# Graph network layer with max and sum aggregation over edges

A Trainium2 kernel in raw Bass, and a series of changes to it. Each change is traced through the code, then its result is given.

The first edge phase runs 52 chunks in 13 rounds of `RING` = 4; most rows of a chunk are gathered into `rows`, and the rest are built on TensorE by one-hot matmuls. For those, VectorE writes shifted source indices in `stage`, TensorE transposes them into `src_ps` in `bank[6]` in `spread_src`, VectorE compares them with `node_wide` in `hots`, and `make_rows` multiplies the result with the bf16 `parts`. In rounds 0 to 11 an extra block per round is built the same way, through `src_psx` and a quarter of the nodes per chunk (`hots_x`, `quarter_x`, `add_x`). `turn1` transposes the rows, `scan1` takes the running maximum within a segment, and ScalarE copies the result out to DRAM; a second phase forms sums in a similar way. The engines are ordered only by counting semaphores such as `staged`, `spread`, `hot_src_ready` and `hotx_ready`.

## The inputs

The reference program's inputs, by name, type and shape:

~~~text
x: float32 [3125, 128]
src: int32 [53125]
dst: int32 [53125]
edge_attr_128: float32 [53125, 128]
L0_gnn_W_fs: float32 [128, 64]
L0_gnn_b_fs: float32 [64]
L0_gnn_W_gn: float32 [128, 128]
L0_gnn_b_gn: float32 [128]
L0_gnn_W_gin: float32 [64, 128]
L0_gnn_b_gin: float32 [128]
L1_gnn_u: float32 [16, 128]
L1_gnn_W1: float32 [128, 512]
L1_gnn_b1: float32 [128]
L1_gnn_W2: float32 [128, 384]
L1_gnn_b2: float32 [128]
~~~

## The kernel

This version passes the check below. Parts that the changes do not touch are left out, as marked.

~~~python
import concourse.bass as bass
from concourse import mybir
from contextlib import ExitStack
N_NODES, N_EDGES, F, FE = 3125, 53125, 128, 64
P = 128
NT = -(-N_NODES // P)
NPAD = NT * P
TG = 4
GROUPS = [range(t, min(t + TG, NT)) for t in range(0, NT, TG)]
NG = len(GROUPS)
AHEAD = 2
LAG = 3
CH = 512
TPC = CH // P
RING = 4
RING2 = 8
NCH = -(-N_EDGES // (CH * RING2)) * RING2
EPAD = NCH * CH
HALF = EPAD // 2
NCH1 = NCH // 2
EC = EPAD // P
TPG = TPC - 1
NSPLIT = 3
QUARTERS = [range(NT * n // RING, NT * (n + 1) // RING) for n in range(RING)]
NHOT = NCH // RING - 1
HC = EC // NCH1
PAIR = 2
XTRA = NCH1 // RING - 1
XK = 1
XJ = TPG - 1
EPS = 1e-5
DST_PAD = NPAD
WARM_UP = (36, 24)
MID = 2048
SKIP = 1 << 17
def gnn_program(nc, x, src1, src_hot1, src2, src_hot2, dst, edge_t, w_fs, b_fs, w_gn, b_gn, w_gin, b_gin, u, w1_t, b1,
# ... lines 37 to 39 left out
    ALU = mybir.AluOpType
    ACT = mybir.ActivationFunctionType
    with ExitStack() as ctx:
        def sb(name, shape, dt=fp32):
            return ctx.enter_context(nc.sbuf_tensor(name, shape, dt))
        def sem(name):
            return ctx.enter_context(nc.semaphore(name))
        def sems(name, n):
            return [sem(f"{name}{i}") for i in range(n)]
        p_tab = nc.dram_tensor("p_tab", (NPAD, FE), fp32).ap()
        b_tab = nc.dram_tensor("b_tab", (NPAD, F), fp32).ap()
        same_dram = nc.dram_tensor("same_dram", (1, EPAD), u8).ap()
        max_rows = nc.dram_tensor("max_rows", (HALF, 2 * FE), fp32).ap()
        seed_rows = nc.dram_tensor("seed_rows", (EPAD, F), fp32).ap()
        sum_rows = nc.dram_tensor("sum_rows", (EPAD, F), fp32).ap()
# ... lines 55 to 103 left out
        same_row = sb("same_row", [P, EC], u8)
        same2 = sb("same2", [P, EPAD], u8)
        sizes = [2 * NT * NSPLIT * FE, 2 * 2 * NT * 2 * P, 4 * NT * FE, 2 * NT * P]
        ends = [sum(sizes[:n + 1]) for n in range(len(sizes))]
        parts, hot_src, rest, hot_x = (same2[:, e - n:e].bitcast(dt)
                                       for e, n, dt in zip(ends, sizes, (bf16, bf16, fp32, bf16)))
        hot_x = hot_x.rearrange("p (t e) -> p t e", t=NT)
        parts = parts.rearrange("p (t c) -> p t c", t=NT)
        hot_src = hot_src.rearrange("p (k t h e) -> p k t h e", k=2, t=NT, h=2)
        rest = rest.rearrange("p (t f) -> p t f", t=NT)
        src_i = sb("src_i", [P, NCH1, 2], i32)
        src_m = sb("src_m", [P, 2, 2], fp16)
        row_parts = sb("row_parts", [P, 2, NSPLIT, 2, FE], bf16)
        row_parts2 = row_parts[:, 0, :, :, :].rearrange("p s h f -> p s (h f)")
        src_x = sb("src_x", [P, XTRA], i32)
        src_mx = sb("src_mx", [P, 1], fp16)
        x_low = sb("x_low", [P, FE])
        src_i2 = sb("src_i2", [P, NHOT], i32)
        src_m2 = sb("src_m2", [P, 1], fp16)
        hot_lo = sb("hot_lo", [P, 2, HC // PAIR, P, PAIR], bf16)
        hot_hi = sb("hot_hi", [P, 2, HC // PAIR, NT, PAIR], bf16)
        ones = sb("ones", [P, P])
        upto = sb("upto", [P, NT])
        before = sb("before", [P, NT])
        seg_begin = sb("seg_begin", [P, NT])
        seg_end = sb("seg_end", [P, NT])
        seg_count = sb("seg_count", [P, NT])
        empty = sb("empty", [P, NT])
        filled = sb("filled", [P, NT])
# ... lines 133 to 143 left out
        rows = sb("rows", [P, RING2, TPC, F])
        edges = sb("edges", [P, RING, CH])
        dst_now, dst_before, dst_hi_i, dst_lo_i = (edges[:, k, 0:EC].bitcast(i32) for k in range(RING))
        seeds = sb("seeds", [P, RING, TPC, F])
        zeros = seeds[:, 0:2, :, :].rearrange("p k r f -> p (k r f)")
        fill = sb("fill", [P, 2, CH])
        msg = sb("msg", [P, 2, CH])
        scan = sb("scan", [P, 2, CH])
        back = sb("back", [P, RING, CH])
        ps = [ctx.enter_context(nc.psum_tensor(f"ps{i}", [P, 2 * CH], fp32)) for i in range(4)]
        bank = [ps[i // 2][:, (i % 2) * CH:(i % 2 + 1) * CH] for i in range(8)]
        hist = bank[4][:, 0:NT]
        seg_ps = bank[4][:, 2 * P:2 * P + 2 * NT]
        row_psx = bank[7][:, 0:NSPLIT * FE]
        src_psx = bank[6][:, P:P + P // 2].bitcast(fp16)
        bias_ps = bank[5][:, 0:2 * F]
        src_ps2 = bank[6][:, 0:P // 2].bitcast(fp16)
        row_ps2 = bank[7][:, 0:NSPLIT * F]
        row_ps = bank[5][:, 0:2 * NSPLIT * FE]
        src_ps = bank[6][:, 0:P].bitcast(fp16).rearrange("p (h e) -> p h e", h=2)
        x_loaded = sems("x_loaded", NG)
        w0_loaded = sem("w0_loaded")
        w12_loaded = sem("w12_loaded")
        dst_loaded = sem("dst_loaded")
        mid_loaded = sem("mid_loaded")
# ... lines 169 to 200 left out
        node_wide_ready = sem("node_wide_ready")
        idents_ready = sem("idents_ready")
        src_loaded = sem("src_loaded")
        hi_made = sem("hi_made")
        rest_made = sem("rest_made")
        mid_made = sem("mid_made")
        parts_ready = sem("parts_ready")
        staged = sem("staged")
        spread = sem("spread")
        hot_src_ready = sem("hot_src_ready")
        row_made = sem("row_made")
        staged_x = sem("staged_x")
        hotx_ready = sem("hotx_ready")
        quarterx_done = sem("quarterx_done")
        x_half = sem("x_half")
        x_summed = sem("x_summed")
        row_split = sem("row_split")
        b_hi_made = sem("b_hi_made")
        b_rest_made = sem("b_rest_made")
        b_mid_made = sem("b_mid_made")
        b_parts_ready = sem("b_parts_ready")
        staged2 = sem("staged2")
        spread2 = sem("spread2")
        hot2_ready = sem("hot2_ready")
        quarter_done = sem("quarter_done")
# ... lines 226 to 273 left out
        def gathers1(k, n):
            return (2 * TPG - 1) * n + 1 if k == XK else 2 * TPG * n
        def gathers2(k):
            return (TPC - 1, int(k == 0)) if k % RING == 0 else (TPC, 0)
        @block.sync
        def _(sp):
            x_v = x.rearrange("(t p) f -> p t f", p=P)
            def load_row(to, row, done):
                sp.dma_start(to, row.unsqueeze(0).to_broadcast([P, to.shape[-1]])).then_inc(done, 16)
            for q, g in enumerate(GROUPS):
                sp.dma_start(xs[:, g.start:g.stop, :], x_v[:, g.start:g.stop, :]).then_inc(x_loaded[q], 16)
# ... lines 285 to 289 left out
                if q == 1:
                    sp.dma_start(w0[:, 0:FE], w_fs).then_inc(w0_loaded, 16)
                    load_row(bias_p[:, :], b_fs, w0_loaded)
                    sp.dma_start(w0[:, FE:], w_gn).then_inc(w0_loaded, 16)
            sp.dma_start(src_i[:, :, :].rearrange("p g h -> p (g h)"), src_hot1).then_inc(src_loaded, 16)
            sp.dma_start(src_i2[:, :], src_hot2).then_inc(src_loaded, 16)
            sp.dma_start(src_x[:, :], src1.rearrange("(i k) p c -> k c p i", k=RING)[XK, 2 * XJ + 1, :, 1:],
                         allow_slow_non_contiguous=True).then_inc(src_loaded, 16)
            seed_blocks = seed_rows.rearrange("(g p r) f -> g p (r f)", p=P, r=2 * TPC)
            def feed1(i, k):
                g = RING * i + k
                if not isinstance(i, int):
                    sp.wait_ge(got1[k], 16 * gathers1(k, i))
                sp.dma_start(pick[:, k, 0:2 * TPG], src1[bass.ds(g, 1), :, :].rearrange("o p c -> (o p) c")
                             ).then_inc(pick1_loaded[k], 16)
            def zero1(i, k):
                g = RING * i + k
                sp.dma_start(seed_blocks[bass.ds(g, 1), :, :].rearrange("o p c -> (o p) c"), zeros[:, :]
                             ).then_inc(zeroed, 16)
# ... lines 309 to 313 left out
            for q, g in enumerate(GROUPS):
                sp.wait_ge(p_relued, q + 1)
                sp.dma_start(p_v[:, g.start:g.stop, :], p_out[:, g.start:g.stop, :]).then_inc(p_stored, 16)
            sp.dma_start(mid_i[:, :], dst[0:1, HALF:HALF + 1].to_broadcast([P, 1])).then_inc(mid_loaded, 16)
            load_row(bias_g2[:, 0, :], b_gn, w12_loaded)
            load_row(bias_g2[:, 1, :], b_gin, w12_loaded)
# ... lines 320 to 337 left out
            for k in range(RING):
                sp.wait_ge(stored1[k], 16 * (NCH1 // RING))
            sp.dma_start(carry[:, :], max_rows[HALF - 1:HALF, 0:FE].to_broadcast([P, FE])).then_inc(carry_loaded, 16)
            b_v = b_tab.rearrange("(t p) f -> p t f", p=P)
            sp.wait_ge(row_made, NCH1)
            sp.wait_ge(quarterx_done, RING * XTRA)
            piece = EPAD // NG // P * P
            for q, g in enumerate(GROUPS):
                e0, e1 = q * piece, (q + 1) * piece if q + 1 < NG else EPAD
                sp.wait_ge(agg_got[q], 16 * len(g))
                sp.dma_start(same2[:, e0:e1], same_dram[0:1, e0:e1].to_broadcast([P, e1 - e0])).then_inc(same2_loaded, 16)
                sp.wait_ge(b_ready, q + 1)
                sp.dma_start(b_v[:, g.start:g.stop, :], ab[:, g.start:g.stop, F:2 * F]).then_inc(b_stored, 16)
            seed_chunks = seed_rows.rearrange("(c p r) f -> c p (r f)", p=P, r=TPC)
            def pick2(i, k):
                c = RING2 * i + k
                if not isinstance(i, int):
                    each, more = gathers2(k)
                    sp.wait_ge(got2[k], 16 * (each * i + more))
                elif k < RING:
                    sp.wait_ge(got1[k], 16 * gathers1(k, NCH1 // RING))
                sp.dma_start(pick[:, k, 0:TPC], src2[bass.ds(c, 1), :, :].rearrange("o p c -> (o p) c")
                             ).then_inc(pick2_loaded[k], 16)
# ... lines 361 to 476 left out
        def _(act):
            def norm_std(q, phase):
                n, g = phase * NG + q, GROUPS[q]
                act.wait_ge(var_done, n + 1)
                nc.scalar.activation(std[:, g.start:g.stop], mv[:, g.start:g.stop, 1], ACT.Sqrt,
                                     bias=eps[:, 0:1]).then_inc(std_done, 1)
            def relu_ht(q, phase):
                n, g = phase * NG + q, GROUPS[q]
                act.wait_ge(ht_made, n + 1)
                nc.scalar.activation(ht[:, g.start:g.stop, :].rearrange("p t f -> p (t f)"),
                                     bank[n % 2][:, 0:len(g) * P], ACT.Relu).then_inc(ht_ready, 1)
            act.wait_ge(dve_consts, 1)
            nc.scalar.activation(std[:, 0:1], eps[:, 0:1], ACT.Sqrt).then_inc(act_warm, 1)
# ... lines 490 to 504 left out
            def store1(i, k):
                g = RING * i + k
                act.wait_ge(back1, g + 1)
                if not (isinstance(i, int) and i == 0):
                    act.wait_ge(stored1[k], 16 * i)
                nc.scalar.copy(back[:, k, :], bank[2 + k % 2]).then_inc(copied1, 1)
                act.wait_ge(copied1, g + 1)
                act.dma_start(max_chunks[bass.ds(g, 1), :, :].rearrange("o p c -> (o p) c"), back[:, k, :]
                              ).then_inc(stored1[k], 16)
            def split_row(i, k):
                g = RING * i + k
                act.wait_ge(row_made, g + 1)
                if not (isinstance(i, int) and g < 2):
                    act.wait_ge(rows_t, g - 1)
                nc.scalar.copy(row_parts[:, k % 2, :, :, :],
                               row_ps.rearrange("p (h s f) -> p s h f", h=2, s=NSPLIT)).then_inc(row_split, 1)
# ... lines 521 to 532 left out
            def copy_agg1(q):
                m = len(GROUPS[q])
                act.wait_ge(agg1_turned, q + 1)
                if q >= 2:
                    act.wait_ge(gin_done, q - 1)
                nc.scalar.copy(agg1_t[:, q % 2, 0:m, :].rearrange("p t f -> p (t f)"), bank[2][0:FE, 0:m * P]
                               ).then_inc(agg1_t_ready, 1)
# ... lines 540 to 542 left out
            for q, g in enumerate(GROUPS):
# ... lines 544 to 547 left out
                nc.scalar.copy(ab[:, g.start:g.stop, F:2 * F],
                               bank[6][:, 0:len(g) * F].rearrange("p (t f) -> p t f", f=F)).then_inc(b_ready, 1)
                if q + AHEAD < NG:
                    norm_std(q + AHEAD, 1)
            sum_chunks = sum_rows.rearrange("(c p r) f -> c p (r f)", p=P, r=TPC)
            def relu2(i, k):
                c = RING2 * i + k
                act.wait_ge(pre_ready, c + 1)
                nc.scalar.activation(msg[:, k % 2, :], msg[:, k % 2, :], ACT.Relu).then_inc(relued, 1)
            def store2(i, k):
                c, k4 = RING2 * i + k, k % RING
                act.wait_ge(back2, c + 1)
                if not (isinstance(i, int) and c < RING):
                    act.wait_ge(stored2[k4], 32 * i + 16 * (k // RING))
                nc.scalar.copy(back[:, k4, :], bank[4 + k % 2]).then_inc(copied2, 1)
                act.wait_ge(copied2, c + 1)
                act.dma_start(sum_chunks[bass.ds(c, 1), :, :].rearrange("o p c -> (o p) c"), back[:, k4, :]
                              ).then_inc(stored2[k4], 16)
            def split_row2(i, k):
                pe_rows = 2 * i + k // RING
                act.wait_ge(quarter_done, RING * (pe_rows + 1))
                if not (isinstance(i, int) and i == 0):
                    act.wait_ge(summed, RING * pe_rows + 1)
                nc.scalar.copy(row_parts2.rearrange("p s f -> p (s f)"), row_ps2).then_inc(row2_split, 1)
            def finish2(i, k, last=False):
                if k % RING == RING - 1 and not (last and k >= RING):
                    split_row2(i, k)
                relu2(i, k)
                if not (isinstance(i, int) and i == 0 and k == 0):
                    store2(i if k else i - 1, (k - 1) % RING2)
# ... lines 578 to 581 left out
            for q, g in enumerate(GROUPS):
                act.wait_ge(b_rest_made, q + 1)
                nc.scalar.copy(b_parts[:, g.start:g.stop, F:2 * F], h[:, q % 2, 0:len(g), :]).then_inc(b_mid_made, 1)
            for k in range(RING2):
                finish2(0, k)
# ... lines 587 to 600 left out
        def _(dve):
# ... lines 602 to 604 left out
            dve.wait_ge(iota_ready, 1)
            nc.vector.tensor_scalar(node_m[:, :], node_i[:, :], MID, None, ALU.subtract).then_inc(node_m_ready, 1)
            def norm_stats(q, phase):
                n, g = phase * NG + q, GROUPS[q]
                for t in g:
                    last = nc.vector.bn_stats(stats[:, t, :], xs[:, t, :])
                last.then_inc(stats_done, 1)
                dve.wait_ge(stats_done, n + 1)
                for t in g:
                    last = nc.vector.bn_aggr(mv[:, t, :], stats[:, t, :])
                last.then_inc(var_done, 1)
# ... lines 616 to 624 left out
            def make_p(q):
# ... lines 626 to 628 left out
                nc.vector.tensor_tensor(p_out[:, g.start:g.stop, :],
                                        bank[2 + q % LAG][:, 0:m * FE].rearrange("p (t f) -> p t f", f=FE),
                                        bias_p[:, :].unsqueeze(1).to_broadcast([P, m, FE]), ALU.add).then_inc(p_pre, 1)
                dve.wait_ge(p_pre, q + 1)
                nc.vector.tensor_scalar_max(p_out[:, g.start:g.stop, :], p_out[:, g.start:g.stop, :], 0.0
# ... lines 634 to 657 left out
            nc.vector.tensor_copy(ident_h[:, :], ident[:, :]).then_inc(idents_ready, 1)
            def stage(i, k):
                g = RING * i + k
                if not (isinstance(i, int) and g < 2):
                    dve.wait_ge(spread, g - 1)
                nc.vector.tensor_scalar(src_m[:, k % 2, :], src_i[:, bass.ds(g, 1), :].rearrange("p o h -> p (o h)"),
                                        MID, None, ALU.subtract).then_inc(staged, 1)
            def hots(i, k):
                g = RING * i + k
                dve.wait_ge(spread, g + 1)
                if not (isinstance(i, int) and g < 2):
                    dve.wait_ge(row_made, g - 1)
                nc.vector.tensor_tensor(hot_src[:, k % 2, :, :, :],
                                        src_ps.unsqueeze(1).to_broadcast([P, NT, 2, P]),
                                        node_wide[:, :, :].unsqueeze(2).to_broadcast([P, NT, 2, P]), ALU.is_equal
                                        ).then_inc(hot_src_ready, 1)
            def stage_x(n):
                if not (isinstance(n, int) and n == 0):
                    dve.wait_ge(spread, RING * n - 2 if not (isinstance(n, int) and n == 1) else 1)
                nc.vector.tensor_scalar(src_mx[:, :], src_x[:, bass.ds(n, 1)], MID, None, ALU.subtract
                                        ).then_inc(staged_x, 1)
            def hots_x(n, k):
                g = QUARTERS[k]
                dve.wait_ge(spread, RING * n + 2 if not (isinstance(n, int) and n == 0) else 1)
                if not (isinstance(n, int) and n == 0):
                    dve.wait_ge(quarterx_done, RING * (n - 1) + k + 1)
                nc.vector.tensor_tensor(hot_x[:, g.start:g.stop, :],
                                        src_psx.unsqueeze(1).to_broadcast([P, len(g), P]),
                                        node_wide[:, g.start:g.stop, :], ALU.is_equal).then_inc(hotx_ready, 1)
            def add_x(n):
                dve.wait_ge(quarterx_done, RING * (n + 1))
                nc.vector.tensor_copy(x_low[:, :], row_psx[:, 2 * FE:]).then_inc(x_half, 1)
                dve.wait_ge(x_half, 2 * n + 1)
                nc.vector.tensor_tensor(x_low[:, :], row_psx[:, FE:2 * FE], x_low[:, :], ALU.add).then_inc(x_half, 1)
                dve.wait_ge(x_half, 2 * n + 2)
                dve.wait_ge(rows_t, RING * n + XK + 1)
                nc.vector.tensor_tensor(rows[:, XK, XJ, FE:], row_psx[:, 0:FE], x_low[:, :], ALU.add
                                        ).then_inc(x_summed, 1)
            dve.wait_ge(src_loaded, 48)
            stage(0, 0)
            stage(0, 1)
            stage_x(0)
            dve.wait_ge(node_wide_ready, 1)
            hots(0, 0)
            dve.wait_ge(hi_made, 1)
            nc.vector.tensor_tensor(rest[:, :, :], p_out[:, :, :], parts[:, :, 0:FE], ALU.subtract).then_inc(rest_made, 1)
            for q, g in enumerate(GROUPS):
                dve.wait_ge(g_made, q + 1)
                dve.wait_ge(h_ready, q + 1)
                nc.vector.tensor_tensor(xs[:, g.start:g.stop, :], xs[:, g.start:g.stop, :],
                                        bank[q % 2][:, 0:len(g) * F].rearrange("p (t f) -> p t f", f=F), ALU.add
                                        ).then_inc(x0_added, 1)
                if q == NG // 2:
                    dve.wait_ge(mid_made, 1)
                    nc.vector.tensor_tensor(parts[:, :, 2 * FE:], rest[:, :, :], parts[:, :, FE:2 * FE], ALU.subtract
                                            ).then_inc(parts_ready, 1)
            nc.vector.tensor_scalar(dst_hi_i[:, :], dst_now[:, :], 7, None, ALU.arith_shift_right)
            nc.vector.tensor_scalar(dst_lo_i[:, :], dst_now[:, :], P - 1, None, ALU.bitwise_and).then_inc(split_dst, 1)
            dve.wait_ge(split_dst, 1)
            nc.vector.tensor_copy(dst_hi[:, :], dst_hi_i[:, :])
            nc.vector.tensor_copy(dst_lo[:, :], dst_lo_i[:, :])
            dve.wait_ge(iota_ready, 1)
            nc.vector.tensor_copy(iota_bf[:, :, :], iota_i[:, :].unsqueeze(2).to_broadcast([P, P, PAIR]))
            nc.vector.tensor_copy(node_f[:, :], node_i[:, :])
            dve.wait_ge(mid_loaded, 16)
            nc.vector.tensor_copy(mid_f[:, :], mid_i[:, :]).then_inc(split_dst, 1)
            dve.wait_ge(split_dst, 2)
            nc.vector.tensor_scalar(is_mid[:, :], node_f[:, :], mid_f[:, 0:1], None, ALU.is_equal)
            dve.wait_ge(w12_loaded, 16 * 8)
            nc.vector.tensor_copy(u0_wide[:, :], u0[:, 0:1].to_broadcast([P, P])).then_inc(u0_ready, 1)
            nc.vector.tensor_tensor(bias_g[:, :], bias_g2[:, 0, :], bias_g2[:, 1, :], ALU.add).then_inc(bias_ready, 1)
            dve.wait_ge(bias_made, 1)
            nc.vector.tensor_tensor(bias_a[:, :], bias_ps[:, 0:F], bias_12[:, 0, :], ALU.add)
            nc.vector.tensor_tensor(bias_y[:, :], bias_ps[:, F:], bias_12[:, 1, :], ALU.add).then_inc(bias_ready, 1)
            def scan1(i, k):
                g = RING * i + k
                peeled = isinstance(i, int) and i == 0
                if not peeled or k >= 2:
                    dve.wait_ge(hist_added, g - 1)
                sets = HC // PAIR
                nc.vector.tensor_tensor(hot_hi[:, k % 2, :, :, :],
                                        dst_hi[:, bass.ds(HC * g, HC)].rearrange("p (s o c) -> p s o c", s=sets, o=1)
                                        .to_broadcast([P, sets, NT, PAIR]),
                                        iota_bf[:, 0:NT, :].unsqueeze(1).to_broadcast([P, sets, NT, PAIR]),
                                        ALU.is_equal)
                nc.vector.tensor_tensor(hot_lo[:, k % 2, :, :, :],
                                        dst_lo[:, bass.ds(HC * g, HC)].rearrange("p (s o c) -> p s o c", s=sets, o=1)
                                        .to_broadcast([P, sets, P, PAIR]),
                                        iota_bf[:, :, :].unsqueeze(1).to_broadcast([P, sets, P, PAIR]),
                                        ALU.is_equal).then_inc(hot_ready, 1)
                if not peeled or k > 0:
                    dve.wait_ge(scanned1, g)
                if not peeled or k >= 2:
                    dve.wait_ge(back1, g - 1)
                dve.wait_ge(rows_t, g + 1)
                nc.vector.tensor_tensor_scan(scan[:, k % 2, :], same1[:, bass.ds(CH * g, CH)], bank[k % 2],
                                             scan[:, (k + 1) % 2, CH - 1:CH], ALU.mult, ALU.max
                                             ).then_inc(scanned1, 1)
            dve.wait_ge(same1_loaded, 32)
            hots_x(0, 0)
            hots(0, 1)
            stage(0, 2)
            def work1(i, k, builds=True, ahead=True):
                scan1(i, k)
                if k == 0 and not (isinstance(i, int) and i == 0):
                    add_x(i - 1)
                if ahead or k + 2 < RING:
                    hots(i + (k + 2) // RING, (k + 2) % RING)
                if (builds and ahead) or (ahead and k + 1 < RING):
                    hots_x(i + (k + 1) // RING, (k + 1) % RING)
                if k == 1 and builds and ahead:
                    stage_x(i + 1)
                if ahead or k + 3 < RING:
                    stage(i + (k + 3) // RING, (k + 3) % RING)
            for k in range(RING):
                work1(0, k)
            with dve.Fori(1, NCH1 // RING - 2) as i:
                for k in range(RING):
                    work1(i, k)
            for k in range(RING):
                work1(NCH1 // RING - 2, k, builds=False)
            for k in range(RING):
                work1(NCH1 // RING - 1, k, builds=False, ahead=False)
            step = [0]
            def link(ins):
                step[0] += 1
                ins.then_inc(seg_step, 1)
                dve.wait_ge(seg_step, step[0])
            dve.wait_ge(hist_done, 1)
            link(nc.vector.tensor_copy(seg_count[:, :], hist))
            dve.wait_ge(seg_moved, 1)
            link(nc.vector.tensor_tensor_scan(upto[:, :], zeros_bf[:, 0:NT], seg_ps[:, NT:], 0.0, ALU.add, ALU.add))
            link(nc.vector.tensor_tensor(before[:, :], upto[:, :], seg_ps[:, NT:], ALU.subtract))
            link(nc.vector.tensor_tensor(seg_begin[:, :], before[:, :], seg_ps[:, 0:NT], ALU.add))
            link(nc.vector.tensor_tensor(seg_end[:, :], seg_begin[:, :], seg_count[:, :], ALU.add))
            nc.vector.tensor_scalar(empty[:, :], seg_count[:, :], 0.0, None, ALU.is_equal)
            nc.vector.tensor_scalar(filled[:, :], seg_count[:, :], 0.0, None, ALU.is_gt)
            link(nc.vector.tensor_scalar(last_f[:, :], seg_end[:, :], -1.0, 0.0, ALU.add, ALU.max))
            link(nc.vector.tensor_scalar(upper[:, :], last_f[:, :], float(HALF), float(1 - EPAD), ALU.is_ge, ALU.mult))
            link(nc.vector.scalar_tensor_tensor(out=max_at_f[:, :], in0=last_f[:, :], scalar=2.0, in1=upper[:, :],
# ... lines 798 to 812 left out
            def nlink(ins):
                nstep[0] += 1
                ins.then_inc(node_step, 1)
                dve.wait_ge(node_step, nstep[0])
            def clean_agg1(q):
                g0, g1 = GROUPS[q].start, GROUPS[q].stop
                dve.wait_ge(agg_got[q], 16 * (g1 - g0))
                nlink(nc.vector.tensor_tensor(agg1[:, g0:g1, :], agg1[:, g0:g1, :],
                                              filled[:, g0:g1].unsqueeze(2).to_broadcast([P, g1 - g0, FE]), ALU.mult))
                nc.vector.tensor_tensor(agg1[:, g0:g1, :], agg1[:, g0:g1, :], carried[:, g0:g1, :], ALU.max
                                        ).then_inc(agg1_ready, 1)
            def add_gin(q):
                g0, g1 = GROUPS[q].start, GROUPS[q].stop
                dve.wait_ge(gin_done, q + 1)
                nc.vector.tensor_tensor(xs[:, g0:g1, :], xs[:, g0:g1, :],
                                        bank[3][:, 0:(g1 - g0) * F].rearrange("p (t f) -> p t f", f=F), ALU.add
                                        ).then_inc(x1_ready, 1)
                dve.wait_ge(x1_ready, q + 1)
# ... lines 831 to 859 left out
            def fill2(i, k):
                c = RING2 * i + k
                peeled = isinstance(i, int) and i == 0
                dve.wait_ge(seeds_t, c + 1)
                if not peeled or k > 0:
                    dve.wait_ge(filled2, c)
                nc.vector.tensor_tensor_scan(fill[:, k % 2, :], same2[:, bass.ds(CH * c, CH)], bank[k % 2],
                                             fill[:, (k + 1) % 2, CH - 1:CH], ALU.mult, ALU.add
                                             ).then_inc(filled2, 1)
            def join2(i, k):
# ... lines 870 to 872 left out
                dve.wait_ge(filled2, c + 1)
                if not peeled or k >= 2:
                    dve.wait_ge(scanned2, c - 1)
                nc.vector.tensor_tensor(msg[:, k % 2, :], fill[:, k % 2, :], bank[2 + k % 2], ALU.add
                                        ).then_inc(pre_ready, 1)
            def scan2(i, k):
                c = RING2 * i + k
                peeled = isinstance(i, int) and i == 0
                dve.wait_ge(relued, c + 1)
                if not peeled or k > 0:
                    dve.wait_ge(scanned2, c)
                if not peeled or k >= 2:
                    dve.wait_ge(back2, c - 1)
                nc.vector.tensor_tensor_scan(scan[:, k % 2, :], same2[:, bass.ds(CH * c, CH)], msg[:, k % 2, :],
                                             scan[:, (k + 1) % 2, CH - 1:CH], ALU.mult, ALU.add
                                             ).then_inc(scanned2, 1)
            def stage2(n):
                if not (isinstance(n, int) and n == 0):
                    dve.wait_ge(spread2, n)
                nc.vector.tensor_scalar(src_m2[:, :], src_i2[:, bass.ds(n, 1)], MID, None, ALU.subtract
                                        ).then_inc(staged2, 1)
            def hots2(i, k):
                c, g = RING2 * i + k, QUARTERS[k % RING]
                dve.wait_ge(spread2, 2 * i + k // RING + 1)
                if not (isinstance(i, int) and c < RING):
                    dve.wait_ge(quarter_done, c - RING + 1)
                nc.vector.tensor_tensor(hot_src2[:, g.start:g.stop, :],
                                        src_ps2.unsqueeze(1).to_broadcast([P, len(g), P]),
                                        node_wide[:, g.start:g.stop, :], ALU.is_equal).then_inc(hot2_ready, 1)
            def work2(i, k, last=False):
                fill2(i, k)
                if not (isinstance(i, int) and i == 0 and k == 0):
                    scan2(i if k else i - 1, (k - 1) % RING2)
                join2(i, k)
                if not (last and k + 2 >= RING):
# ... lines 908 to 911 left out
            for q in range(NG + 1):
# ... lines 913 to 921 left out
                if q > 0:
                    g0, g1 = GROUPS[q - 1].start, GROUPS[q - 1].stop
                    dve.wait_ge(b_mid_made, q)
                    dve.wait_ge(b_rest_made, min(q + 1, NG))
                    nc.vector.tensor_tensor(b_parts[:, g0:g1, 2 * F:3 * F], h[:, (q - 1) % 2, 0:g1 - g0, :],
                                            b_parts[:, g0:g1, F:2 * F], ALU.subtract).then_inc(b_parts_ready, 1)
# ... lines 928 to 938 left out
            def clean_agg2(q):
                g0, g1 = GROUPS[q].start, GROUPS[q].stop
                dve.wait_ge(agg_got[q], 32 * (g1 - g0))
                nc.vector.tensor_tensor(agg2[:, g0:g1, 0:F], agg2[:, g0:g1, 0:F],
                                        filled[:, g0:g1].unsqueeze(2).to_broadcast([P, g1 - g0, F]), ALU.mult
                                        ).then_inc(agg2_ready, 1)
            clean_agg2(0)
            for q in range(NG):
# ... lines 947 to 951 left out
                nc.vector.tensor_tensor(res[:, q % 2, 0:m, :],
                                        bank[q][:, 0:m * F].rearrange("p (t f) -> p t f", f=F),
                                        bias_y[:, :].unsqueeze(1).to_broadcast([P, m, F]), ALU.add).then_inc(out_pre, 1)
                dve.wait_ge(out_pre, q + 1)
                nc.vector.scalar_tensor_tensor(out=xs[:, g0:g1, :].rearrange("p t f -> p (t f)"),
                                               in0=res[:, q % 2, 0:m, :].rearrange("p t f -> p (t f)"), scalar=0.0,
                                               in1=xs[:, g0:g1, :].rearrange("p t f -> p (t f)"),
                                               op0=ALU.max, op1=ALU.add).then_inc(out_ready, 1)
        @block.tensor
        def _(pe):
            def turn_h(q, phase):
                n = phase * NG + q
                pe.wait_ge(h_ready, n + 1)
                if n >= 2:
                    pe.wait_ge(ht_ready, n - 1)
                for j in range(len(GROUPS[q])):
                    last = nc.tensor.transpose(bank[n % 2][:, j * P:(j + 1) * P], h[:, n % 2, j, :], ident[:, :])
                last.then_inc(ht_made, 1)
            def times(to, q, weights, made, stop=True):
                w = weights.shape[-1]
                for j, t in enumerate(GROUPS[q]):
                    last = nc.tensor.matmul(to[:, j * w:(j + 1) * w], ht[:, t, :], weights, start=True, stop=stop)
                last.then_inc(made, 1)
            def warm_up(n):
                for _ in range(n):
                    nc.tensor.matmul(bank[7][:, 0:P], zeros_bf[:, :], zeros_bf[:, :], start=True, stop=True)
# ... lines 978 to 982 left out
            for q in range(NG):
                if q + 1 < NG:
                    turn_h(q + 1, 0)
                pe.wait_ge(ht_ready, q + 1)
                if q >= LAG:
                    pe.wait_ge(p_pre, q - LAG + 1)
                times(bank[2 + q % LAG], q, w0[:, 0:FE], p_made)
            def spread_src(i, k, x=None):
                g = RING * i + k
                pe.wait_ge(staged, g + 1)
                if not (isinstance(i, int) and g == 0):
                    pe.wait_ge(hot_src_ready, g)
                if not isinstance(i, int):
                    pe.wait_ge(hotx_ready, g - 1)
                elif g > 0:
                    pe.wait_ge(hotx_ready, min(max(g - 1, 1), RING * XTRA))
                for half in range(2):
                    last = nc.tensor.transpose(src_ps[:, half, :],
                                               src_m[:, k % 2, half:half + 1].to_broadcast([P, P]), ident_h[:, :])
                if x is not None:
                    pe.wait_ge(staged_x, x + 1)
                    last = nc.tensor.transpose(src_psx, src_mx[:, 0:1].to_broadcast([P, P]), ident_h[:, :])
                last.then_inc(spread, 1)
            def quarter_x(n, k):
                pe.wait_ge(hotx_ready, RING * n + k + 1)
                if k == 0 and not (isinstance(n, int) and n == 0):
                    pe.wait_ge(x_summed, n)
                for t in QUARTERS[k]:
                    last = nc.tensor.matmul(row_psx, hot_x[:, t, :], parts[:, t, :], start=(t == 0), stop=(t == NT - 1))
                last.then_inc(quarterx_done, 1)
            pe.wait_ge(idents_ready, 1)
            spread_src(0, 0, x=0)
            for q in range(NG):
                if q >= 2:
# ... lines 1017 to 1022 left out
            def make_rows(i, k):
                g = RING * i + k
                pe.wait_ge(hot_src_ready, g + 1)
                if not (isinstance(i, int) and g < 1):
                    pe.wait_ge(row_split, g)
                for half in range(2):
                    for t in range(NT):
                        last = nc.tensor.matmul(row_ps[:, half * NSPLIT * FE:(half + 1) * NSPLIT * FE],
                                                hot_src[:, k % 2, t, half, :], parts[:, t, :],
                                                start=(t == 0), stop=(t == NT - 1))
                last.then_inc(row_made, 1)
            def turn1(i, k, builds=True, ahead=True):
                g = RING * i + k
                peeled = isinstance(i, int) and i == 0
                pe.wait_ge(got1[k], 16 * gathers1(k, i + 1))
                if k == XK and not peeled:
                    pe.wait_ge(x_summed, i)
                if not peeled or k >= 2:
                    pe.wait_ge(scanned1, g - 1)
                for j in range(TPG):
                    nc.tensor.transpose(bank[k % 2][:, j * P:(j + 1) * P], rows[:, k, j, :], ident[:, :])
                pe.wait_ge(row_split, g + 1)
                for s in range(NSPLIT):
                    last = nc.tensor.matmul(bank[k % 2][:, TPG * P:], row_parts[:, k % 2, s, :, :].rearrange("p h f -> p (h f)"),
                                            ident_bf[:, :], start=(s == 0), stop=(s == NSPLIT - 1))
                last.then_inc(rows_t, 1)
                if ahead or k + 2 < RING:
                    spread_src(i + (k + 2) // RING, (k + 2) % RING,
                               x=i + 1 if k == RING - 1 and builds and ahead else None)
                pe.wait_ge(hot_ready, g + 1)
                for j in range(HC):
                    last = nc.tensor.matmul(hist, hot_lo[:, k % 2, j // PAIR, :, j % PAIR],
                                            hot_hi[:, k % 2, j // PAIR, :, j % PAIR], start=False, stop=False)
                last.then_inc(hist_added, 1)
                if ahead or k + 1 < RING:
                    make_rows(i + (k + 1) // RING, (k + 1) % RING)
                if ahead:
                    quarter_x(i, k)
                pe.wait_ge(scanned1, g + 1)
                if not peeled or k >= 2:
                    pe.wait_ge(copied1, g - 1)
                for j in range(TPC):
                    last = nc.tensor.transpose(bank[2 + k % 2][:, j * P:(j + 1) * P], scan[:, k % 2, j::TPC],
                                               ident[:, :])
                last.then_inc(back1, 1)
            pe.wait_ge(x0_added, NG)
            pe.wait_ge(parts_ready, 1)
            pe.wait_ge(bias_ready, 2)
            spread_src(0, 1)
            make_rows(0, 0)
            for k in range(RING):
                turn1(0, k)
            with pe.Fori(1, NCH1 // RING - 2) as i:
                for k in range(RING):
                    turn1(i, k)
            for k in range(RING):
                turn1(NCH1 // RING - 2, k, builds=False)
            for k in range(RING):
                turn1(NCH1 // RING - 1, k, builds=False, ahead=False)
            nc.tensor.matmul(hist, zeros_bf[:, :], zeros_bf[:, 0:NT], start=False, stop=True).then_inc(hist_done, 1)
            pe.wait_ge(seg_step, 1)
            nc.tensor.matmul(seg_ps[:, 0:NT], below[:, :], seg_count[:, :], start=True, stop=True)
            nc.tensor.matmul(seg_ps[:, NT:], ones[:, :], seg_count[:, :], start=True, stop=True).then_inc(seg_moved, 1)
            pe.wait_ge(copied1, NCH1)
            pe.wait_ge(bias_ready, 2)
            def turn_agg1(q):
                pe.wait_ge(agg1_ready, q + 1)
                if q > 0:
                    pe.wait_ge(agg1_t_ready, q)
                for j, t in enumerate(GROUPS[q]):
                    last = nc.tensor.transpose(bank[2][0:FE, j * P:(j + 1) * P], agg1[:, t, :], ident[:, :])
                last.then_inc(agg1_turned, 1)
            def gin(q):
                pe.wait_ge(agg1_t_ready, q + 1)
                if q > 0:
                    pe.wait_ge(x1_ready, q)
                for j in range(len(GROUPS[q])):
                    last = nc.tensor.matmul(bank[3][:, j * F:(j + 1) * F], agg1_t[:, q % 2, j, :], wgin[:, :],
                                            start=True, stop=True)
                last.then_inc(gin_done, 1)
# ... lines 1103 to 1155 left out
            def spread2_src(n):
                pe.wait_ge(staged2, n + 1)
                if not (isinstance(n, int) and n == 0):
                    pe.wait_ge(hot2_ready, RING * n)
                nc.tensor.transpose(src_ps2, src_m2[:, 0:1].to_broadcast([P, P]), ident_h[:, :]).then_inc(spread2, 1)
            def quarter2(i, k):
                c = RING2 * i + k
# ... lines 1163 to 1169 left out
            def work2(i, k, last=False):
                front2(i, k)
                if k % RING == 2 and not last:
                    spread2_src(2 * i + k // RING + 1)
                if not (last and k >= RING):
                    quarter2(i, k)
                if not (isinstance(i, int) and i == 0 and k == 0):
                    back_2(i if k else i - 1, (k - 1) % RING2)
# ... lines 1178 to 1193 left out
            def turn_agg2(q):
                pe.wait_ge(agg2_ready, q + 1)
                if q > 0:
                    pe.wait_ge(agg2_t_ready, q)
                for j, t in enumerate(GROUPS[q]):
                    last = nc.tensor.transpose(bank[7][:, j * P:(j + 1) * P], agg2[:, t, 0:F], ident[:, :])
                last.then_inc(agg2_turned, 1)
# ... lines 1201 to 1207 left out
def kernel(x, src, dst, edge_attr_128, L0_gnn_W_fs, L0_gnn_b_fs, L0_gnn_W_gn, L0_gnn_b_gn, L0_gnn_W_gin,
# ... lines 1209 to 1229 left out
    ins = [nc.dram_tensor(name, a.shape, mybir.dt.from_np(a.dtype), kind="ExternalInput").ap()
           for name, a in arrays.items()]
    out = nc.dram_tensor("out", (N_NODES, F), mybir.dt.float32, kind="ExternalOutput").ap()
# ... lines 1233 to 1236 left out
~~~

## The check

Each version is built for the chip and then run in the instruction-level simulator with its race detector on. The run must end, and the outputs must be finite and agree with the reference within bounds. A version can fail by a data race (a PSUM bank conflict among them), a semaphore race, a deadlock, NaN or inf, wrong values, a read of memory that it has not written, or a refusal by the build. The simulator fills memory that was never written with NaN and refuses most reads of bytes that still belong to an earlier tile.

## Change 1, to the kernel above

~~~diff
--- before.py
+++ after.py
@@ -117,6 +117,7 @@
         row_parts2 = row_parts[:, 0, :, :, :].rearrange("p s h f -> p s (h f)")
         src_x = sb("src_x", [P, XTRA], i32)
         src_mx = sb("src_mx", [P, 1], fp16)
+        src_wx = sb("src_wx", [P, P], fp16)
         x_low = sb("x_low", [P, FE])
         src_i2 = sb("src_i2", [P, NHOT], i32)
         src_m2 = sb("src_m2", [P, 1], fp16)
@@ -153,7 +154,7 @@
         ps = [ctx.enter_context(nc.psum_tensor(f"ps{i}", [P, 2 * CH], fp32)) for i in range(4)]
         bank = [ps[i // 2][:, (i % 2) * CH:(i % 2 + 1) * CH] for i in range(8)]
         hist = bank[4][:, 0:NT]
-        seg_ps = bank[4][:, 2 * P:2 * P + 2 * NT]
+        seg_ps = bank[4][:, P:P + 2 * NT]
         row_psx = bank[7][:, 0:NSPLIT * FE]
         src_psx = bank[6][:, P:P + P // 2].bitcast(fp16)
         bias_ps = bank[5][:, 0:2 * F]
@@ -210,6 +211,7 @@
         hot_src_ready = sem("hot_src_ready")
         row_made = sem("row_made")
         staged_x = sem("staged_x")
+        copied_x = sem("copied_x")
         hotx_ready = sem("hotx_ready")
         quarterx_done = sem("quarterx_done")
         x_half = sem("x_half")
@@ -673,16 +675,19 @@
                                         ).then_inc(hot_src_ready, 1)
             def stage_x(n):
                 if not (isinstance(n, int) and n == 0):
-                    dve.wait_ge(spread, RING * n - 2 if not (isinstance(n, int) and n == 1) else 1)
+                    dve.wait_ge(spread, RING * n - 2)
                 nc.vector.tensor_scalar(src_mx[:, :], src_x[:, bass.ds(n, 1)], MID, None, ALU.subtract
                                         ).then_inc(staged_x, 1)
+            def copy_x(n):
+                dve.wait_ge(spread, RING * n + 2 if not (isinstance(n, int) and n == 0) else 1)
+                nc.vector.tensor_copy(src_wx[:, :], src_psx).then_inc(copied_x, 1)
             def hots_x(n, k):
                 g = QUARTERS[k]
-                dve.wait_ge(spread, RING * n + 2 if not (isinstance(n, int) and n == 0) else 1)
+                dve.wait_ge(copied_x, n + 1)
                 if not (isinstance(n, int) and n == 0):
                     dve.wait_ge(quarterx_done, RING * (n - 1) + k + 1)
                 nc.vector.tensor_tensor(hot_x[:, g.start:g.stop, :],
-                                        src_psx.unsqueeze(1).to_broadcast([P, len(g), P]),
+                                        src_wx[:, :].unsqueeze(1).to_broadcast([P, len(g), P]),
                                         node_wide[:, g.start:g.stop, :], ALU.is_equal).then_inc(hotx_ready, 1)
             def add_x(n):
                 dve.wait_ge(quarterx_done, RING * (n + 1))
@@ -699,6 +704,7 @@
             stage_x(0)
             dve.wait_ge(node_wide_ready, 1)
             hots(0, 0)
+            copy_x(0)
             dve.wait_ge(hi_made, 1)
             nc.vector.tensor_tensor(rest[:, :, :], p_out[:, :, :], parts[:, :, 0:FE], ALU.subtract).then_inc(rest_made, 1)
             for q, g in enumerate(GROUPS):
@@ -754,21 +760,24 @@
                                              scan[:, (k + 1) % 2, CH - 1:CH], ALU.mult, ALU.max
                                              ).then_inc(scanned1, 1)
             dve.wait_ge(same1_loaded, 32)
+            stage(0, 2)
+            hots(0, 1)
             hots_x(0, 0)
-            hots(0, 1)
-            stage(0, 2)
+            stage(0, 3)
             def work1(i, k, builds=True, ahead=True):
                 scan1(i, k)
                 if k == 0 and not (isinstance(i, int) and i == 0):
                     add_x(i - 1)
                 if ahead or k + 2 < RING:
                     hots(i + (k + 2) // RING, (k + 2) % RING)
+                if k == RING - 1 and builds and ahead:
+                    copy_x(i + 1)
                 if (builds and ahead) or (ahead and k + 1 < RING):
                     hots_x(i + (k + 1) // RING, (k + 1) % RING)
                 if k == 1 and builds and ahead:
                     stage_x(i + 1)
-                if ahead or k + 3 < RING:
-                    stage(i + (k + 3) // RING, (k + 3) % RING)
+                if ahead:
+                    stage(i + 1, k)
             for k in range(RING):
                 work1(0, k)
             with dve.Fori(1, NCH1 // RING - 2) as i:
@@ -992,10 +1001,8 @@
                 pe.wait_ge(staged, g + 1)
                 if not (isinstance(i, int) and g == 0):
                     pe.wait_ge(hot_src_ready, g)
-                if not isinstance(i, int):
-                    pe.wait_ge(hotx_ready, g - 1)
-                elif g > 0:
-                    pe.wait_ge(hotx_ready, min(max(g - 1, 1), RING * XTRA))
+                if k == 2:
+                    pe.wait_ge(copied_x, i + 1)
                 for half in range(2):
                     last = nc.tensor.transpose(src_ps[:, half, :],
                                                src_m[:, k % 2, half:half + 1].to_broadcast([P, P]), ident_h[:, :])
@@ -1046,9 +1053,6 @@
                     last = nc.tensor.matmul(bank[k % 2][:, TPG * P:], row_parts[:, k % 2, s, :, :].rearrange("p h f -> p (h f)"),
                                             ident_bf[:, :], start=(s == 0), stop=(s == NSPLIT - 1))
                 last.then_inc(rows_t, 1)
-                if ahead or k + 2 < RING:
-                    spread_src(i + (k + 2) // RING, (k + 2) % RING,
-                               x=i + 1 if k == RING - 1 and builds and ahead else None)
                 pe.wait_ge(hot_ready, g + 1)
                 for j in range(HC):
                     last = nc.tensor.matmul(hist, hot_lo[:, k % 2, j // PAIR, :, j % PAIR],
@@ -1058,6 +1062,9 @@
                     make_rows(i + (k + 1) // RING, (k + 1) % RING)
                 if ahead:
                     quarter_x(i, k)
+                if ahead or k + 3 < RING:
+                    spread_src(i + (k + 3) // RING, (k + 3) % RING,
+                               x=i + 1 if k == 2 and builds and ahead else None)
                 pe.wait_ge(scanned1, g + 1)
                 if not peeled or k >= 2:
                     pe.wait_ge(copied1, g - 1)
@@ -1068,8 +1075,10 @@
             pe.wait_ge(x0_added, NG)
             pe.wait_ge(parts_ready, 1)
             pe.wait_ge(bias_ready, 2)
+            pe.wait_ge(copied_x, 1)
             spread_src(0, 1)
             make_rows(0, 0)
+            spread_src(0, 2)
             for k in range(RING):
                 turn1(0, k)
             with pe.Fori(1, NCH1 // RING - 2) as i:
~~~

The change copies `src_psx` into a new SBUF buffer `src_wx` for `hots_x` to read, issues `stage` and most `spread_src` calls one step earlier, and moves `seg_ps` within `bank[4]`. Two things are to be checked: whether each `copy_x` overwrites `src_wx` only after the earlier `hots_x` reads of it have finished, and whether `copied_x` reaches every count that `spread_src` waits for at `k == 2`.

`hots_x(0, 3)` reads `src_wx` in `work1(0, 2)`, directly after `hots(1, 0)`, and raises `hotx_ready` to 4. `copy_x(1)` overwrites `src_wx` in `work1(0, 3)` behind a wait for `spread` 6. That count comes from `spread_src(1, 1)`, which waited for `hot_src_ready` 5, raised by `hots(1, 0)`, and which follows `quarter_x(0, 2)`, which needs `hotx_ready` 3. The waits of `scan1(0, 3)` and `hots(1, 1)`, among them `rows_t` 4 and `row_made` 4, are met before `quarter_x(0, 3)`, the first step that asks for `hotx_ready` 4.

So no semaphore orders the read before the overwrite: a data race on `src_wx`. What breaks for certain is the detector's rule; five Vector instructions lie between, and the Trainium skill's page on VectorE finds one intervening op enough to remove stale reads, though it measured reads after writes, so harm on a chip is unlikely rather than excluded.

`copied_x` rises once by `copy_x(0)` and eleven times in rounds 0 to 10, to 12. `turn1(11, 3)` calls `spread_src(12, 2)`, which waits for 13. That is a second fault, a hang, but it lies in round 11, and the race comes in round 0.

Verdict: it fails with a data race.

Result: the version failed with a data race.

~~~text
RaceCondition: Single-core race (core 0)
WRITE(src_wx) without proper synchronization with prior op READ(src_wx) which is DVE instruction #133, but this WRITE is only synchronized with DVE instructions through #132.
Prior Instruction I-1917 : DVE TensorTensor wait:S[copied_x]>=1 out=[dt.bfloat16@same2_set+23104:[[26624, 128], [1, 896]]] in=[dt.float16@src_wx_set:[[128, 128], [0, 7], [1, 128]], dt.float16@agg2_t_set+2304:[[4096, 128], [1, 896]]] op=AluOpType.is_equal  update:S[hotx_ready]++1
Current Instruction I-1931 : DVE TensorCopy wait:S[spread]>=6 out=[dt.float16@src_wx_set:[[128, 128], [1, 128]]] in=[dt.float16@ps3_set+256:[[2048, 128], [1, 128]]]  update:S[copied_x]++1
~~~

## Change 2, to the kernel above

~~~diff
--- before.py
+++ after.py
@@ -117,6 +117,7 @@
         row_parts2 = row_parts[:, 0, :, :, :].rearrange("p s h f -> p s (h f)")
         src_x = sb("src_x", [P, XTRA], i32)
         src_mx = sb("src_mx", [P, 1], fp16)
+        src_wx = sb("src_wx", [P, P], fp16)
         x_low = sb("x_low", [P, FE])
         src_i2 = sb("src_i2", [P, NHOT], i32)
         src_m2 = sb("src_m2", [P, 1], fp16)
@@ -153,7 +154,7 @@
         ps = [ctx.enter_context(nc.psum_tensor(f"ps{i}", [P, 2 * CH], fp32)) for i in range(4)]
         bank = [ps[i // 2][:, (i % 2) * CH:(i % 2 + 1) * CH] for i in range(8)]
         hist = bank[4][:, 0:NT]
-        seg_ps = bank[4][:, 2 * P:2 * P + 2 * NT]
+        seg_ps = bank[4][:, P:P + 2 * NT]
         row_psx = bank[7][:, 0:NSPLIT * FE]
         src_psx = bank[6][:, P:P + P // 2].bitcast(fp16)
         bias_ps = bank[5][:, 0:2 * F]
@@ -210,6 +211,7 @@
         hot_src_ready = sem("hot_src_ready")
         row_made = sem("row_made")
         staged_x = sem("staged_x")
+        copied_x = sem("copied_x")
         hotx_ready = sem("hotx_ready")
         quarterx_done = sem("quarterx_done")
         x_half = sem("x_half")
@@ -673,12 +675,17 @@
                                         ).then_inc(hot_src_ready, 1)
             def stage_x(n):
                 if not (isinstance(n, int) and n == 0):
-                    dve.wait_ge(spread, RING * n - 2 if not (isinstance(n, int) and n == 1) else 1)
+                    dve.wait_ge(spread, RING * n - 2)
                 nc.vector.tensor_scalar(src_mx[:, :], src_x[:, bass.ds(n, 1)], MID, None, ALU.subtract
                                         ).then_inc(staged_x, 1)
+            def copy_x(n):
+                dve.wait_ge(spread, RING * n + 2 if not (isinstance(n, int) and n == 0) else 1)
+                if not (isinstance(n, int) and n == 0):
+                    dve.wait_ge(hotx_ready, RING * n)
+                nc.vector.tensor_copy(src_wx[:, :], src_psx).then_inc(copied_x, 1)
             def hots_x(n, k):
                 g = QUARTERS[k]
-                dve.wait_ge(spread, RING * n + 2 if not (isinstance(n, int) and n == 0) else 1)
+                dve.wait_ge(copied_x, n + 1)
                 if not (isinstance(n, int) and n == 0):
                     dve.wait_ge(quarterx_done, RING * (n - 1) + k + 1)
                 nc.vector.tensor_tensor(hot_x[:, g.start:g.stop, :],
@@ -699,6 +706,7 @@
             stage_x(0)
             dve.wait_ge(node_wide_ready, 1)
             hots(0, 0)
+            copy_x(0)
             dve.wait_ge(hi_made, 1)
             nc.vector.tensor_tensor(rest[:, :, :], p_out[:, :, :], parts[:, :, 0:FE], ALU.subtract).then_inc(rest_made, 1)
             for q, g in enumerate(GROUPS):
@@ -754,21 +762,24 @@
                                              scan[:, (k + 1) % 2, CH - 1:CH], ALU.mult, ALU.max
                                              ).then_inc(scanned1, 1)
             dve.wait_ge(same1_loaded, 32)
+            stage(0, 2)
+            hots(0, 1)
             hots_x(0, 0)
-            hots(0, 1)
-            stage(0, 2)
+            stage(0, 3)
             def work1(i, k, builds=True, ahead=True):
                 scan1(i, k)
                 if k == 0 and not (isinstance(i, int) and i == 0):
                     add_x(i - 1)
                 if ahead or k + 2 < RING:
                     hots(i + (k + 2) // RING, (k + 2) % RING)
+                if k == RING - 1 and builds and ahead:
+                    copy_x(i + 1)
                 if (builds and ahead) or (ahead and k + 1 < RING):
                     hots_x(i + (k + 1) // RING, (k + 1) % RING)
                 if k == 1 and builds and ahead:
                     stage_x(i + 1)
-                if ahead or k + 3 < RING:
-                    stage(i + (k + 3) // RING, (k + 3) % RING)
+                if ahead:
+                    stage(i + 1, k)
             for k in range(RING):
                 work1(0, k)
             with dve.Fori(1, NCH1 // RING - 2) as i:
@@ -992,10 +1003,8 @@
                 pe.wait_ge(staged, g + 1)
                 if not (isinstance(i, int) and g == 0):
                     pe.wait_ge(hot_src_ready, g)
-                if not isinstance(i, int):
-                    pe.wait_ge(hotx_ready, g - 1)
-                elif g > 0:
-                    pe.wait_ge(hotx_ready, min(max(g - 1, 1), RING * XTRA))
+                if k == 2 and not (isinstance(i, int) and i == XTRA):
+                    pe.wait_ge(copied_x, i + 1)
                 for half in range(2):
                     last = nc.tensor.transpose(src_ps[:, half, :],
                                                src_m[:, k % 2, half:half + 1].to_broadcast([P, P]), ident_h[:, :])
@@ -1046,9 +1055,6 @@
                     last = nc.tensor.matmul(bank[k % 2][:, TPG * P:], row_parts[:, k % 2, s, :, :].rearrange("p h f -> p (h f)"),
                                             ident_bf[:, :], start=(s == 0), stop=(s == NSPLIT - 1))
                 last.then_inc(rows_t, 1)
-                if ahead or k + 2 < RING:
-                    spread_src(i + (k + 2) // RING, (k + 2) % RING,
-                               x=i + 1 if k == RING - 1 and builds and ahead else None)
                 pe.wait_ge(hot_ready, g + 1)
                 for j in range(HC):
                     last = nc.tensor.matmul(hist, hot_lo[:, k % 2, j // PAIR, :, j % PAIR],
@@ -1058,6 +1064,9 @@
                     make_rows(i + (k + 1) // RING, (k + 1) % RING)
                 if ahead:
                     quarter_x(i, k)
+                if ahead or k + 3 < RING:
+                    spread_src(i + (k + 3) // RING, (k + 3) % RING,
+                               x=i + 1 if k == 2 and builds and ahead else None)
                 pe.wait_ge(scanned1, g + 1)
                 if not peeled or k >= 2:
                     pe.wait_ge(copied1, g - 1)
@@ -1068,8 +1077,10 @@
             pe.wait_ge(x0_added, NG)
             pe.wait_ge(parts_ready, 1)
             pe.wait_ge(bias_ready, 2)
+            pe.wait_ge(copied_x, 1)
             spread_src(0, 1)
             make_rows(0, 0)
+            spread_src(0, 2)
             for k in range(RING):
                 turn1(0, k)
             with pe.Fori(1, NCH1 // RING - 2) as i:
~~~

The change adds `copy_x`, which copies `src_psx` into `src_wx` and increments `copied_x`, gates `hots_x` and `spread_src` on that semaphore, issues spreads earlier, and moves `seg_ps`. Two things are to be checked: whether every `hots_x` read of `src_psx` is ordered against the `spread_src` transposes into `bank[6]`, and whether `copied_x` reaches every count that `spread_src` waits for.

`hots_x` still reads `src_psx.unsqueeze(1).to_broadcast([P, len(g), P])`, and `src_psx` and `src_ps` are both views of `bank[6]`. Ahead of round 0 VectorE runs `stage(0, 2)`, `hots(0, 1)`, `hots_x(0, 0)`, `stage(0, 3)`, while TensorE runs `spread_src(0, 1)`, `make_rows(0, 0)`, `spread_src(0, 2)`. The last of these waits for `staged` 3, `hot_src_ready` 2 and `copied_x` 1. They are raised by `stage(0, 2)`, `hots(0, 1)` and `copy_x(0)`, all issued before `hots_x(0, 0)`, and the waits on `hotx_ready` in `spread_src` are deleted.

The transpose into `src_ps` can therefore write `bank[6]` while `hots_x(0, 0)` reads it. The columns differ, but the Trainium skill's page on PSUM states that two engines in one bank and quadrant collide whichever bytes they touch, so a chip can be harmed too.

`copied_x` gets 1 increment from `copy_x(0)` and 11 from rounds 0 to 10. `spread_src(i, 2)` asks for i + 1 up to 12, and i = `XTRA` = 12 is exempt. These counts are reached, so the unordered access to `bank[6]` decides.

Verdict: it fails with a data race.

Result: the version failed with a data race.

~~~text
PsumBankConflict: PSUM bank conflict (core 0): PE WRITE(ps3) and the earlier DVE READ(ps3) both use PSUM bank 6, partitions 0-31, and nothing orders them: the earlier instruction is DVE instruction #114 and engine PE is only synchronized with DVE instructions through #113. Two engines may not access one 2048-byte PSUM bank within the same 32-partition quadrant at the same time, reads included and whether or not their bytes overlap (here partitions 0-127 on DVE and 0-127 on PE): the bank is one single-ported RAM per partition and the hardware does not arbitrate. On trn2 the NEFF runs to completion and NRT reports TRAINIUM_NC_ERROR_TYPE_PSUM_COLLISION (NRT_EXEC_COMPLETED_WITH_ERR, code 1004), a colliding read can return corrupted data and a colliding Activation or DVE write is mostly dropped; measured for every pairing of a PE write, an Activation read or write and a DVE read or write in one block, clean across quadrants and across banks. Order the two with a semaphore wait, or put them on different banks. (neuron-cc's scheduler fences such pairs, in a pass concourse does not run; Tile serializes the accesses to each PSUM bank.)
[cut]
~~~

## Change 3, to the kernel above

This one passes the check and is taken as given; a later change starts from it.

~~~diff
--- before.py
+++ after.py
@@ -117,6 +117,7 @@
         row_parts2 = row_parts[:, 0, :, :, :].rearrange("p s h f -> p s (h f)")
         src_x = sb("src_x", [P, XTRA], i32)
         src_mx = sb("src_mx", [P, 1], fp16)
+        src_wx = sb("src_wx", [P, P], fp16)
         x_low = sb("x_low", [P, FE])
         src_i2 = sb("src_i2", [P, NHOT], i32)
         src_m2 = sb("src_m2", [P, 1], fp16)
@@ -153,7 +154,7 @@
         ps = [ctx.enter_context(nc.psum_tensor(f"ps{i}", [P, 2 * CH], fp32)) for i in range(4)]
         bank = [ps[i // 2][:, (i % 2) * CH:(i % 2 + 1) * CH] for i in range(8)]
         hist = bank[4][:, 0:NT]
-        seg_ps = bank[4][:, 2 * P:2 * P + 2 * NT]
+        seg_ps = bank[4][:, P:P + 2 * NT]
         row_psx = bank[7][:, 0:NSPLIT * FE]
         src_psx = bank[6][:, P:P + P // 2].bitcast(fp16)
         bias_ps = bank[5][:, 0:2 * F]
~~~

## Change 4, on top of change 3

~~~diff
--- before.py
+++ after.py
@@ -211,6 +211,7 @@
         hot_src_ready = sem("hot_src_ready")
         row_made = sem("row_made")
         staged_x = sem("staged_x")
+        copied_x = sem("copied_x")
         hotx_ready = sem("hotx_ready")
         quarterx_done = sem("quarterx_done")
         x_half = sem("x_half")
@@ -674,16 +675,21 @@
                                         ).then_inc(hot_src_ready, 1)
             def stage_x(n):
                 if not (isinstance(n, int) and n == 0):
-                    dve.wait_ge(spread, RING * n - 2 if not (isinstance(n, int) and n == 1) else 1)
+                    dve.wait_ge(spread, RING * n - 2)
                 nc.vector.tensor_scalar(src_mx[:, :], src_x[:, bass.ds(n, 1)], MID, None, ALU.subtract
                                         ).then_inc(staged_x, 1)
+            def copy_x(n):
+                dve.wait_ge(spread, RING * n + 2 if not (isinstance(n, int) and n == 0) else 1)
+                if not (isinstance(n, int) and n == 0):
+                    dve.wait_ge(hotx_ready, RING * n)
+                nc.vector.tensor_copy(src_wx[:, :], src_psx).then_inc(copied_x, 1)
             def hots_x(n, k):
                 g = QUARTERS[k]
-                dve.wait_ge(spread, RING * n + 2 if not (isinstance(n, int) and n == 0) else 1)
+                dve.wait_ge(copied_x, n + 1)
                 if not (isinstance(n, int) and n == 0):
                     dve.wait_ge(quarterx_done, RING * (n - 1) + k + 1)
                 nc.vector.tensor_tensor(hot_x[:, g.start:g.stop, :],
-                                        src_psx.unsqueeze(1).to_broadcast([P, len(g), P]),
+                                        src_wx[:, :].unsqueeze(1).to_broadcast([P, len(g), P]),
                                         node_wide[:, g.start:g.stop, :], ALU.is_equal).then_inc(hotx_ready, 1)
             def add_x(n):
                 dve.wait_ge(quarterx_done, RING * (n + 1))
@@ -700,6 +706,7 @@
             stage_x(0)
             dve.wait_ge(node_wide_ready, 1)
             hots(0, 0)
+            copy_x(0)
             dve.wait_ge(hi_made, 1)
             nc.vector.tensor_tensor(rest[:, :, :], p_out[:, :, :], parts[:, :, 0:FE], ALU.subtract).then_inc(rest_made, 1)
             for q, g in enumerate(GROUPS):
@@ -755,21 +762,24 @@
                                              scan[:, (k + 1) % 2, CH - 1:CH], ALU.mult, ALU.max
                                              ).then_inc(scanned1, 1)
             dve.wait_ge(same1_loaded, 32)
+            stage(0, 2)
+            hots(0, 1)
             hots_x(0, 0)
-            hots(0, 1)
-            stage(0, 2)
+            stage(0, 3)
             def work1(i, k, builds=True, ahead=True):
                 scan1(i, k)
                 if k == 0 and not (isinstance(i, int) and i == 0):
                     add_x(i - 1)
                 if ahead or k + 2 < RING:
                     hots(i + (k + 2) // RING, (k + 2) % RING)
+                if k == RING - 1 and builds and ahead:
+                    copy_x(i + 1)
                 if (builds and ahead) or (ahead and k + 1 < RING):
                     hots_x(i + (k + 1) // RING, (k + 1) % RING)
                 if k == 1 and builds and ahead:
                     stage_x(i + 1)
-                if ahead or k + 3 < RING:
-                    stage(i + (k + 3) // RING, (k + 3) % RING)
+                if ahead:
+                    stage(i + 1, k)
             for k in range(RING):
                 work1(0, k)
             with dve.Fori(1, NCH1 // RING - 2) as i:
@@ -993,10 +1003,8 @@
                 pe.wait_ge(staged, g + 1)
                 if not (isinstance(i, int) and g == 0):
                     pe.wait_ge(hot_src_ready, g)
-                if not isinstance(i, int):
-                    pe.wait_ge(hotx_ready, g - 1)
-                elif g > 0:
-                    pe.wait_ge(hotx_ready, min(max(g - 1, 1), RING * XTRA))
+                if k == 2 and not (isinstance(i, int) and i == XTRA):
+                    pe.wait_ge(copied_x, i + 1)
                 for half in range(2):
                     last = nc.tensor.transpose(src_ps[:, half, :],
                                                src_m[:, k % 2, half:half + 1].to_broadcast([P, P]), ident_h[:, :])
@@ -1047,9 +1055,6 @@
                     last = nc.tensor.matmul(bank[k % 2][:, TPG * P:], row_parts[:, k % 2, s, :, :].rearrange("p h f -> p (h f)"),
                                             ident_bf[:, :], start=(s == 0), stop=(s == NSPLIT - 1))
                 last.then_inc(rows_t, 1)
-                if ahead or k + 2 < RING:
-                    spread_src(i + (k + 2) // RING, (k + 2) % RING,
-                               x=i + 1 if k == RING - 1 and builds and ahead else None)
                 pe.wait_ge(hot_ready, g + 1)
                 for j in range(HC):
                     last = nc.tensor.matmul(hist, hot_lo[:, k % 2, j // PAIR, :, j % PAIR],
@@ -1059,6 +1064,9 @@
                     make_rows(i + (k + 1) // RING, (k + 1) % RING)
                 if ahead:
                     quarter_x(i, k)
+                if ahead or k + 3 < RING:
+                    spread_src(i + (k + 3) // RING, (k + 3) % RING,
+                               x=i + 1 if k == 2 and builds and ahead else None)
                 pe.wait_ge(scanned1, g + 1)
                 if not peeled or k >= 2:
                     pe.wait_ge(copied1, g - 1)
@@ -1069,8 +1077,10 @@
             pe.wait_ge(x0_added, NG)
             pe.wait_ge(parts_ready, 1)
             pe.wait_ge(bias_ready, 2)
+            pe.wait_ge(copied_x, 1)
             spread_src(0, 1)
             make_rows(0, 0)
+            spread_src(0, 2)
             for k in range(RING):
                 turn1(0, k)
             with pe.Fori(1, NCH1 // RING - 2) as i:
~~~

The change has `copy_x` move `src_psx` into `src_wx`, makes `hots_x` read that copy, and issues `stage` and `spread_src` one step earlier under the new semaphore `copied_x`. Two things are to be checked: whether each `copy_x` read of `src_psx` is ordered against every `spread_src` write into `bank[6]`, and whether the waits on `copied_x`, `spread` and `staged` can all be met through the last round.

`copy_x(0)` waits for `spread` 1, and the next transposes, `spread_src(0, 1)`, stand behind `pe.wait_ge(copied_x, 1)`. For n from 1 to 11 `copy_x(n)` waits for `spread` 4n + 2, raised by `spread_src(n, 1)`, whose last transpose wrote `src_psx`. The next spread, `spread_src(n, 2)`, waits for `copied_x` n + 1. Each read thus lies between two neighbouring writes. `src_wx` is covered by `hotx_ready` 4n before the copy and `copied_x` n + 1 after it.

`copied_x` reaches 1 + 11 = 12; `spread_src(i, 2)` asks for at most 12, since i = 12 is exempt. `stage` runs 4 + 48 = 52 times and `spread_src` 3 + 48 + 1 = 52 times, enough for chunk 51.

No circle forms. `turn1` of chunk g spreads chunk g + 3, which needs `stage` from `work1` of g - 1 and `hots` of g + 2 from `work1` of g. That `hots` needs `spread` g + 3 and `row_made` g + 1, both from `turn1` of g - 1, and the `scan1` ahead of it needs `rows_t` g + 1, raised before the spread. For `spread_src(n, 2)`, where g = 4n - 1, `copied_x` n + 1 comes right after that `hots`, from `copy_x(n)`, whose `spread` 4n + 2 and `hotx_ready` 4n come from `turn1` and `work1` of g - 1. For g = 0, what is said to come from g - 1 is done ahead of round 0.

Verdict: it passes the check.

Result: the version passed the check.

## Change 5, on top of change 4

~~~diff
--- before.py
+++ after.py
@@ -154,7 +154,7 @@
         ps = [ctx.enter_context(nc.psum_tensor(f"ps{i}", [P, 2 * CH], fp32)) for i in range(4)]
         bank = [ps[i // 2][:, (i % 2) * CH:(i % 2 + 1) * CH] for i in range(8)]
         hist = bank[4][:, 0:NT]
-        seg_ps = bank[4][:, P:P + 2 * NT]
+        seg_ps = bank[4][:, 2 * P:2 * P + 2 * NT]
         row_psx = bank[7][:, 0:NSPLIT * FE]
         src_psx = bank[6][:, P:P + P // 2].bitcast(fp16)
         bias_ps = bank[5][:, 0:2 * F]
~~~

The change moves `seg_ps` from column `P` of `bank[4]` back to column `2 * P`, with its width unchanged. Two things are to be checked: whether `seg_ps` at these columns lies inside `bank[4]` and overlaps neither `hist` nor another live value, and whether the `start=True` matmuls into `seg_ps` come only after `hist` has been completed and copied to `seg_count`.

`bank[4]` has `CH` = 512 columns. `hist` takes columns 0 to 24, and `seg_ps`, 2 * 25 = 50 wide from 2 * 128, takes 256 to 305. The two are disjoint and both end inside the bank. `store2` copies all of `bank[4 + k % 2]`, and the final addition reads `bank[q][:, 0:m * F]`, 512 columns at q = 4. Values that span every column meet `seg_ps` alike at column 128 or 256, so the move changes no order against them. `make_p` reads columns 0 to 255 of `bank[4]` at q = 2 and 5, which `seg_ps` at 256 no longer meets.

The last `hist` matmul carries `stop=True` and raises `hist_done` to 1. VectorE waits for it, copies `hist` to `seg_count`, and `link` raises `seg_step` to 1. Only behind `pe.wait_ge(seg_step, 1)` do the two `start=True` matmuls run, so the written-bits that they clear belong to a sum already finished and copied. The second clears bits but not the first one's data. The Trainium skill's page on TensorE states that matmuls complete in program order, so `seg_moved`, attached to the second, covers both halves that VectorE reads.

Verdict: it passes the check.

Result: the version passed the check.
